# A change to a kernel

A Trainium2 kernel in raw Bass. Each change is traced through the code before it is run; then its result is given, and at the end why.

## The inputs

The reference program's inputs, by name, type and shape:

~~~text
x: float32 [4, 256, 128]
ctx_512: float32 [4, 1601, 64]
L0_attn_Wq: float32 [128, 256]
L0_attn_Wk: float32 [128, 256]
L0_attn_Wv: float32 [128, 256]
L0_attn_Wo: float32 [256, 128]
L0_xattn_Wk: float32 [128, 128]
L0_xattn_bk: float32 [128]
L0_xattn_Wq: float32 [128, 128]
L0_xattn_bq: float32 [128]
L0_xattn_Wv: float32 [128, 128]
L0_xattn_bv: float32 [128]
L0_xattn_Wck: float32 [64, 128]
L0_xattn_bck: float32 [128]
L0_xattn_Wcq: float32 [128, 128]
L0_xattn_bcq: float32 [128]
L0_xattn_Wcv: float32 [64, 128]
L0_xattn_bcv: float32 [128]
L0_xattn_Wp: float32 [128, 128]
L0_xattn_bp: float32 [128]
L0_ffn_gate_W: float32 [8, 128]
L0_ffn_W_gate: float32 [8, 512, 128]
L0_ffn_W_up: float32 [8, 512, 128]
L0_ffn_W_down: float32 [8, 128, 512]
L1_attn_w_qkv: float32 [3072, 128]
L1_attn_w_fproj: float32 [64, 32]
L1_attn_b_fproj: float32 [64]
L1_attn_w_out: float32 [128, 1024]
L1_attn_b_out: float32 [128]
L1_xattn_ln1_g: float32 [128]
L1_xattn_ln1_b: float32 [128]
L1_xattn_ln2_g: float32 [128]
L1_xattn_ln2_b: float32 [128]
L1_xattn_a1_wq: float32 [16, 128, 32]
L1_xattn_a1_wk: float32 [16, 128, 32]
L1_xattn_a1_wv: float32 [16, 128, 32]
L1_xattn_a1_li1_w: float32 [512, 128]
L1_xattn_a1_li1_b: float32 [128]
L1_xattn_a1_lnx_g: float32 [128]
L1_xattn_a1_lnx_b: float32 [128]
L1_xattn_a1_lny_g: float32 [128]
L1_xattn_a1_lny_b: float32 [128]
L1_xattn_a1_ln3_g: float32 [128]
L1_xattn_a1_ln3_b: float32 [128]
L1_xattn_a1_li2_w: float32 [128, 512]
L1_xattn_a1_li2_b: float32 [512]
L1_xattn_a1_li3_w: float32 [512, 128]
L1_xattn_a1_li3_b: float32 [128]
L1_xattn_a2_wq: float32 [16, 128, 32]
L1_xattn_a2_wk: float32 [16, 64, 32]
L1_xattn_a2_wv: float32 [16, 64, 32]
L1_xattn_a2_li1_w: float32 [512, 128]
L1_xattn_a2_li1_b: float32 [128]
L1_xattn_a2_lnx_g: float32 [128]
L1_xattn_a2_lnx_b: float32 [128]
L1_xattn_a2_lny_g: float32 [64]
L1_xattn_a2_lny_b: float32 [64]
L1_xattn_a2_ln3_g: float32 [128]
L1_xattn_a2_ln3_b: float32 [128]
L1_xattn_a2_li2_w: float32 [128, 512]
L1_xattn_a2_li2_b: float32 [512]
L1_xattn_a2_li3_w: float32 [512, 128]
L1_xattn_a2_li3_b: float32 [128]
L1_ffn_centroids: float32 [8, 128]
L1_ffn_ln_g: float32 [8, 128]
L1_ffn_ln_b: float32 [8, 128]
L1_ffn_w1: float32 [8, 512, 128]
L1_ffn_b1: float32 [8, 512]
L1_ffn_w2: float32 [8, 128, 512]
L1_ffn_b2: float32 [8, 128]
~~~

## The kernel

This version passes the check below. Parts that the changes do not touch are left out, as marked.

~~~python
import itertools
from contextlib import ExitStack
import numpy as np
import concourse.bass as bass
from concourse import mybir
F32 = mybir.dt.float32
BF16 = mybir.dt.bfloat16
ALU = mybir.AluOpType
ACT = mybir.ActivationFunctionType
AX = mybir.AxisListType
P = 128
B = 4
# ... lines 13 to 15 left out
T_CTX = 1601
KT_CTX = -(-T_CTX // P)
TAIL = T_CTX - (KT_CTX - 1) * P
NT = B * N // P
H = 16
BH = B * H
# ... lines 22 to 26 left out
ONES = float(np.frombuffer(np.array([0x3F803F80], np.uint32).tobytes(), np.float32)[0])
# ... lines 28 to 37 left out
    def at(self, n):
        return n + self.base
# ... lines 40 to 45 left out
    at, n = {}, 0
    for name, w in widths:
        at[name] = (n, w)
# ... lines 49 to 75 left out
def stage_setup(nc, k, ctx, d):
# ... lines 77 to 95 left out
    for name in ("loaded", "filled", "vfilled", "mm", "read", "mm2", "act", "pool", "vec",
# ... lines 97 to 99 left out
                 "values0", "values1", "added", "divided", "inverted", "out",
# ... lines 101 to 112 left out
    with nc.Block() as block:
# ... lines 114 to 117 left out
        def _(g):
            f = sems["filled"]
# ... lines 120 to 142 left out
    sems["filled"].passed(16)
def stage_norm(nc, k, src, dst, gain=None, shift=None):
    vec, act = k.sems["vec"], k.sems["act"]
# ... lines 146 to 222 left out
class Scratch:
# ... lines 224 to 256 left out
    def load_pairs(self, sp, sem, dst, s, G, low):
        R, D = self.R, self.D
        if self.thin:
            for n, part in enumerate(self.part):
                v = self.ap[part][bass.ds(s * (G * D), G * D), :].rearrange("(g two d) t -> two d g t", two=2, g=G // 2)
                row = n * D + (2 if n * D >= low else 0)
                for half in range(2):
                    sp.dma_start(dst[64 * half + row:64 * half + row + D, :, :], v[half]).then_inc(sem.s, 16)
            return
        v = self.ap[0].rearrange("r s t -> (r s) t")[bass.ds(s * (G * R), G * R), :].rearrange(
            "(g two r) t -> two r g t", two=2, g=G // 2)
        for half in range(2):
            at = 64 * half
            sp.dma_start(dst[at:at + low, :, :], v[half][0:low]).then_inc(sem.s, 16)
            sp.dma_start(dst[at + low + 2:at + 2 + R, :, :], v[half][low:R]).then_inc(sem.s, 16)
# ... lines 272 to 287 left out
        self.G = P // self.DP
# ... lines 289 to 296 left out
    mm, read, act, vec, pool = (k.sems[n] for n in ("mm", "read", "act", "vec", "pool"))
# ... lines 298 to 303 left out
    before = []
# ... lines 305 to 399 left out
def stage_attention(nc, k, name, T, scale, mask, qs, ks, vals, out):
    cross = T == T_CTX
    fp32 = qs.exact
    dt = F32 if fp32 else BF16
    passes, R, G, DP = qs.passes, qs.R, vals.G, vals.DP
    paired = cross and passes == 1 and R == 48
    SR = 64 if fp32 else 32 if paired else 96
    NSH = 1 if fp32 else 2
    RS = R if fp32 or paired else SR
    KR = R + NSH
    GC = G // 2 if paired else G
    ident = k.ident if fp32 else k.identb
    NS = BH // G
    KT = KT_CTX if cross else 2
    NBUF = 4
# ... lines 415 to 431 left out
    (scores, scores_read, negmax, shift_t, shift_in, st_ready, exp_done, probs_used, out_read,
     masked, vec, filled, divided, inverted) = (k.sems[n] for n in (
         "scores", "scores_read", "negmax", "shift_t", "shift_in", "st_ready", "exp_done", "probs_used",
         "out_read", "masked", "vec", "filled", "divided", "inverted"))
    ops = [k.sems["ops%d" % n] for n in range(NBUF)]
    arrived = [k.sems["values%d" % n] for n in range(2)]
    NDMA = 12 if paired else qs.loads + ks.loads
# ... lines 439 to 442 left out
    vfilled = k.sems["vfilled"]
    with ExitStack() as ctx:
        def sb(n, shape, dtype=F32):
            return ctx.enter_context(nc.sbuf_tensor(name + "_" + n, shape, dtype))
        TOP = 64 + KR if paired else SR + NSH
        qb = sb("qb", [TOP, NBUF, passes, GC, N], dt)
        kflat = sb("kb", [TOP, NBUF * passes * GC * T], dt)
        kb = kflat[:, :].rearrange("p (n a g t) -> p n a g t", n=NBUF, a=passes, g=GC)
        qz = sb("qz", [TOP, NBUF, GC, N], dt) if paired else None
# ... lines 452 to 458 left out
        def ones_of_k(r):
            return kflat[r:r + NSH, :].bitcast(F32)
        def rows_of(p, shifted):
            return SR + NSH if shifted and p == 0 else (RS if p == 0 else R)
# ... lines 463 to 472 left out
        with nc.Block() as block:
            @block.sync
            def _(sp):
                def load_qk(s, buf):
                    if paired:
                        qs.load_pairs(sp, ops[buf], qz[:, buf, :, :], s, G, SR)
                        ks.load_pairs(sp, ops[buf], kb[:, buf, 0, :, :], s, G, SR)
                        qs.load_pairs(sp, ops[buf], qb[:, buf, 0, :, :], s, G, SR)
                        return
                    for dst, scr in ((qb, qs), (kb, ks)):
                        scr.load(sp, ops[buf], dst[:, buf, :, :, :], s, G)
# ... lines 484 to 496 left out
                if RS > R:
                    sp.wait_ge(filled.s, filled.at(NF))
                    sp.wait_ge(vfilled.s, vfilled.at(NVF))
# ... lines 500 to 506 left out
            def _(pe):
                def score_slot(s, buf, j):
                    if j == 0:
                        pe.wait_ge(ops[buf].s, (s - buf) * (16 * NDMA // NBUF) + (16 * NDMA + ops[buf].base))
# ... lines 511 to 518 left out
                    for g in range(g0, g0 + ng):
                        o = bank[:, (g - g0) * n:(g - g0 + 1) * n]
                        if paired:
                            at, gg = 64 * (g % 2), g // 2
                            ins = pe.matmul(o, qz[at:at + KR, buf, gg, qt * P:(qt + 1) * P],
                                            kb[at:at + KR, buf, 0, gg, k0:k0 + n], start=True, stop=True)
                            continue
                        r = rows_of(0, False)
                        ins = pe.matmul(o, qb[0:r, buf, 0, g, qt * P:(qt + 1) * P], kb[0:r, buf, 0, g, k0:k0 + n],
# ... lines 528 to 541 left out
                def transposed_scores(s, buf, grp):
# ... lines 543 to 547 left out
                    for kt in groups[grp]:
                        rows = tile_rows(kt)
                        for g in range(G):
                            c, q0 = st_columns(g, kt)
                            o = banks[0:rows, c:c + N - q0]
                            if paired:
                                at, gg = 64 * (g % 2), g // 2
                                ins = pe.matmul(o, kb[at:at + KR, buf, 0, gg, kt * P:kt * P + rows],
                                                qb[at:at + KR, buf, 0, gg, :], start=True, stop=True)
                                continue
                            for p in range(passes):
                                r = rows_of(p, True)
                                ins = pe.matmul(o, kb[0:r, buf, p, g, kt * P:kt * P + rows],
                                                qb[0:r, buf, p, g, q0:N], start=(p == 0), stop=(p == passes - 1))
# ... lines 562 to 625 left out
                pe.wait_ge(filled.s, filled.at(NF))
                pe.wait_ge(vfilled.s, vfilled.at(NVF))
# ... lines 628 to 638 left out
            def _(v):
# ... lines 640 to 675 left out
                def invert(s, buf, piece):
# ... lines 677 to 681 left out
                    if piece == PIECES - 1:
                        ins.then_inc(inverted.s, 1)
# ... lines 684 to 695 left out
                if RS > R:
                    for r in (32, 64):
                        v.memset(kb[r:r + 32, :, :, :, :], 0.0).then_inc(vfilled.s, 1)
                if RS > R or paired:
                    v.memset(ones_of_k(SR), ONES).then_inc(vfilled.s, 1)
# ... lines 701 to 706 left out
            def _(a):
                def shift(s, buf):
                    a.wait_ge(shift_t.s, (s + 1) + shift_t.base)
                    for g in range(0, G, 2):
                        to = (qb[32 * g + SR:32 * g + SR + NSH, buf, 0, :, :] if paired
                              else qb[SR:SR + NSH, buf, 0, g:g + 2, :])
# ... lines 713 to 715 left out
                def step(s, buf, more=True):
# ... lines 717 to 727 left out
                    a.wait_ge(divided.s, (s - 1) + divided.base)
# ... lines 729 to 736 left out
            def _(g_):
                if folded:
                    g_.memset(sums[:, :, 0:N], 0.0).then_inc(filled.s, 1)
                    g_.wait_ge(filled.s, filled.at(1))
                if RS > R:
                    for r in (32, 64):
                        g_.memset(qb[r:r + 32, :, :, :, :], 0.0).then_inc(filled.s, 1)
                if paired:
                    for r in (SR, 64 + SR):
                        g_.memset(qz[r:r + NSH, :, :, :], 0.0).then_inc(filled.s, 1)
                    g_.memset(ones_of_k(64 + SR), ONES).then_inc(filled.s, 1)
                if RS == R and not paired:
                    g_.memset(kb[SR:SR + NSH, :, 0, :, :] if fp32 else ones_of_k(SR), 1.0 if fp32 else ONES).then_inc(
                        filled.s, 1)
                g_.wait_ge(filled.s, filled.at(NF))
                def masks(s, buf):
                    keep = k.keep_kq[:, :].unsqueeze(1).broadcast_to([P, G, P])
                    for kt in range(2):
                        ring = (buf * NG + kt) % 2
                        g_.wait_ge(exp_done.s, (s * NG + (kt + 1)) + exp_done.base)
                        g_.wait_ge(probs_used.s, (s * NG + (kt - 1)) + probs_used.base)
                        i = prob[:, ring, :].rearrange("p (g n) -> p g n", g=G)
                        g_.tensor_tensor(pm[:, ring, kt, :, :], i[:, :, kt * P:(kt + 1) * P], keep,
                                         ALU.mult).then_inc(masked.s, 1)
                def divide(s, buf):
                    g_.wait_ge(inverted.s, (s + 1) + inverted.base)
                    g_.tensor_tensor(out[:, bass.ds(s * N, N)], sums[:, buf % 2, 0:N], sums[:, buf % 2, N:2 * N],
                                     ALU.mult).then_inc(divided.s, 1)
                def both(s, buf, more=True):
                    if mask == "after" and more:
                        masks(s + 1, (buf + 1) % NBUF)
                    divide(s, buf)
                if mask == "after":
                    masks(0, 0)
                rounds(g_, NS - NBUF, NBUF, both)
                for r in range(NBUF):
                    both(NS - NBUF + r, r, more=(r < NBUF - 1))
    for s_, n_ in [(scores, NS * NSL + 3 * folded), (scores_read, NS * NSL + 3 * folded), (negmax, NS),
                   (shift_t, NS), (shift_in, NS), (st_ready, NS * NG), (exp_done, NS * NG),
                   (probs_used, NS * NG), (out_read, NS), (divided, NS), (inverted, NS),
                   (masked, NS * NG if mask == "after" else 0), (vec, VI * NS), (filled, NF), (vfilled, NVF)] \
            + [(o, NS // NBUF * 16 * NDMA) for o in ops] + [(o, NS // 2 * 16 * NVD) for o in arrived]:
        s_.passed(n_)
def stage_long(nc, k, name, scale, qs, ks, vals, spare, out):
    NS, G, KT, NBUF, SLOTS, EARLY = BH // 4, 4, KT_CTX, 4, 16, 6
    SR, KR, LOADS = 32, 50, 36
    (scores, scores_read, negmax, shift_t, shift_in, st_ready, exp_done, probs_used, out_read, spread_t, logged, inverted,
     divided, vec, filled, vfilled, widened) = (k.sems[n] for n in (
         "scores", "scores_read", "negmax", "shift_t", "shift_in", "st_ready", "exp_done", "probs_used", "out_read", "mm2",
         "act", "inverted", "divided", "vec", "filled", "vfilled", "pool"))
    ops = [k.sems["ops%d" % n] for n in range(NBUF)]
    def tile_rows(t):
        return TAIL if t == KT - 1 else P
    def issued(n):
        return min(NS * SLOTS, SLOTS + min((n + EARLY) * SLOTS // KT, 3 * (n + 1) // 2 + 1))
    ring = [("shift", 0, 0)]
    for s in range(NS):
        for t in range(KT):
            ring += [("part", s * KT + t, h) for h in range(2)]
            if t == 1 and s > 0:
                ring.append(("spread", s - 1, 0))
            if t == KT - 2 and s + 1 < NS:
                ring.append(("shift", s + 1, 0))
    ring.append(("spread", NS - 1, 0))
    place = {unit: n for n, unit in enumerate(ring)}
    with ExitStack() as ctx:
        def sb(n, shape, dtype=F32):
            return ctx.enter_context(nc.sbuf_tensor(name + "_" + n, shape, dtype))
        qb = sb("qb", [64 + KR, NBUF, 2, N], BF16)
        qz = sb("qz", [64 + KR, NBUF, 2, N], BF16)
        kflat = sb("kb", [64 + KR, NBUF * 2 * T_CTX], BF16)
        kb = kflat[:, :].rearrange("p (n g t) -> p n g t", n=NBUF, g=2)
        vs = spare[:, 12 * N:12 * N + 2 * KT * P].rearrange("p (n t c) -> p n t c", n=2, t=KT)
        prob = spare[:, 0:12 * N].rearrange("p (n h c) -> p n h c", n=3, h=2)
        mxp = sb("mxp", [P, 2 * G, 4])
        mx = sb("mx", [P, 2 * G])
        negm = sb("negm", [P, 2, 2 * G, 2], BF16)
        sums = sb("sums", [P, 2, N])
        lg = sb("lg", [P, 2, N])
        inv = sb("inv", [P, 2, N])
        def bank(unit):
            return (4, 5, 7)[place[unit] % 3]
        with nc.Block() as block:
            @block.sync
            def _(sp):
                def keys_and_queries(s):
# ... lines 823 to 829 stand in the diff
                        sp.wait_ge(st_ready.s, st_ready.at(2 * s * KT))
                    keys_and_queries(s + 3)
                for n in range(NBUF):
                    sp.wait_ge(ops[n].s, ops[n].at(16 * LOADS * NS // NBUF))
# ... lines 834 to 841 stand in the diff
                def widen(s):
                    b, j = divmod(s, 4)
                    if s > 1:
                        g_.wait_ge(probs_used.s, probs_used.at((s - 1) * KT))
                    for rows, ts in ((P, slice(0, KT - 1)), (TAIL, slice(KT - 1, KT))):
                        g_.tensor_copy(vs[0:rows, s % 2, ts, :].rearrange("p t (g c) -> p t g c", g=G)[:, :, :, 0:8],
# ... lines 848 to 853 stand in the diff
                    g_.wait_ge(inverted.s, inverted.at(s + 1))
                    g_.tensor_tensor(out[:, s * N:(s + 1) * N], sums[:, s % 2, :], inv[:, s % 2, :],
                                     ALU.mult).then_inc(divided.s, 1)
            @block.tensor
            def _(pe):
                def free(unit):
                    if place[unit] < 3:
                        return
                    kind, n, h = ring[place[unit] - 3]
                    if kind == "part":
                        pe.wait_ge(exp_done.s, exp_done.at(2 * n + h + 1))
                    elif kind == "shift":
                        pe.wait_ge(shift_in.s, shift_in.at(2 * n + 2))
                    else:
                        pe.wait_ge(logged.s, logged.at(n + 1))
# ... lines 869 to 874 stand in the diff
                        pe.wait_ge(scores_read.s, scores_read.at(i - 1))
                    for h in range(2):
                        r = slice(64 * h, 64 * h + KR)
                        ins = pe.matmul(k.ps[:, i % 2 * 2 + h, 0:401], qz[r, s % NBUF, gg, qt * P:(qt + 1) * P],
                                        kb[r, s % NBUF, gg, c * 400:c * 400 + 401], start=True, stop=True)
                    ins.then_inc(scores.s, 1)
                def shift_rows(s):
                    unit = ("shift", s, 0)
                    free(unit)
                    pe.wait_ge(negmax.s, negmax.at(s + 1))
                    for g in range(G):
                        for qt in range(2):
                            c0 = g // 2 * N + qt * P
                            ins = pe.matmul(k.ps[32 * (g % 2):32 * (g % 2) + 2, bank(unit), c0:c0 + P],
                                            negm[:, s % 2, qt * G + g, :], k.identb[:, :], start=True, stop=True)
                    ins.then_inc(shift_t.s, 1)
                def transposed_scores(n):
                    s, t = divmod(n, KT)
                    rows = tile_rows(t)
                    if t == 0:
                        pe.wait_ge(shift_in.s, shift_in.at(2 * s + 2))
                    for h in range(2):
                        free(("part", n, h))
                    for gg in range(2):
                        for h in range(2):
                            r = slice(64 * h, 64 * h + KR)
                            ins = pe.matmul(k.ps[0:rows, bank(("part", n, h)), gg * N:(gg + 1) * N],
                                            kb[r, s % NBUF, gg, t * P:t * P + rows], qb[r, s % NBUF, gg, :],
                                            start=True, stop=True)
                            if gg == 1:
                                ins.then_inc(st_ready.s, 1)
                def weigh(n):
                    s, t = divmod(n, KT)
                    rows = tile_rows(t)
                    pe.wait_ge(exp_done.s, exp_done.at(2 * n + 2))
                    if t == 0:
                        pe.wait_ge(out_read.s, out_read.at(s))
                        pe.wait_ge(widened.s, widened.at(2 * s + 2))
                    for g in range(G):
                        ins = pe.matmul(k.ps[32 * g:32 * g + 32, 6, 0:N], vs[0:rows, s % 2, t, 32 * g:32 * g + 32],
                                        prob[0:rows, n % 3, g % 2, g // 2 * N:(g // 2 + 1) * N],
                                        start=(t == 0), stop=(t == KT - 1), skip_group_check=True)
                    ins.then_inc(probs_used.s, 1)
                def denominators(s):
                    unit = ("spread", s, 0)
                    free(unit)
                    pe.wait_ge(out_read.s, out_read.at(s + 1))
                    pe.matmul(k.ps[:, bank(unit), 0:N], k.spread[:, :], sums[:, s % 2, :],
                              start=True, stop=True).then_inc(spread_t.s, 1)
                pe.wait_ge(filled.s, filled.at(3))
                pe.wait_ge(vfilled.s, vfilled.at(1))
                for i in range(SLOTS):
                    plain_scores(i)
                shift_rows(0)
                done = SLOTS
                for n in range(NS * KT):
                    s, t = divmod(n, KT)
                    transposed_scores(n)
                    if t == 1 and s > 0:
                        denominators(s - 1)
                    if t == KT - 2 and s + 1 < NS:
                        shift_rows(s + 1)
                    while done < issued(n):
                        plain_scores(done)
                        done += 1
                    if n > 0:
                        weigh(n - 1)
                weigh(NS * KT - 1)
# ... lines 943 to 949 stand in the diff
                        gg, qt, c = j // 8, j // 4 % 2, j % 4
                        v.wait_ge(scores.s, scores.at(i + 1))
                        if j == 0 and s > 0:
                            v.wait_ge(vec.s, vec.at(2 * s - 1))
                        v.tensor_reduce(mxp[:, qt * G + 2 * gg:qt * G + 2 * gg + 2, c:c + 1],
                                        k.ps[:, i % 2 * 2:i % 2 * 2 + 2, 0:401], AX.X, ALU.max).then_inc(scores_read.s, 1)
                    v.wait_ge(scores_read.s, scores_read.at(SLOTS * (s + 1)))
                    v.tensor_reduce(mx[:, :], mxp[:, :, :], AX.X, ALU.max).then_inc(vec.s, 1)
                    v.wait_ge(vec.s, vec.at(2 * s + 1))
                    if s > 1:
                        v.wait_ge(shift_t.s, shift_t.at(s - 1))
                    high, low = negm[:, s % 2, :, 0], negm[:, s % 2, :, 1]
                    v.tensor_scalar(high, mx[:, :], -1.0, None, ALU.mult).then_inc(vec.s, 1)
                    v.wait_ge(vec.s, vec.at(2 * s + 2))
                    v.scalar_tensor_tensor(out=low, in0=mx[:, :], scalar=-1.0, in1=high,
# ... lines 965 to 970 stand in the diff
                    for h in range(2):
                        a.activation(qb[64 * h + SR:64 * h + SR + 2, s % NBUF, :, :].rearrange("p g n -> p (g n)"),
                                     k.ps[32 * h:32 * h + 2, bank(("shift", s, 0)), 0:2 * N],
                                     ACT.Copy).then_inc(shift_in.s, 1)
                def exponent(n, h):
                    rows = tile_rows(n % KT)
                    a.wait_ge(st_ready.s, st_ready.at(2 * n + h + 1))
                    if n > 2 and h == 0:
                        a.wait_ge(probs_used.s, probs_used.at(n - 2))
                    a.activation(prob[0:rows, n % 3, h, :], k.ps[0:rows, bank(("part", n, h)), :], ACT.Exp,
                                 scale=scale).then_inc(exp_done.s, 1)
                def results(s):
                    a.wait_ge(probs_used.s, probs_used.at((s + 1) * KT))
                    if s > 1:
                        a.wait_ge(divided.s, divided.at(s - 1))
                    a.activation(sums[:, s % 2, :], k.ps[:, 6, 0:N], ACT.Copy).then_inc(out_read.s, 1)
                def invert(s):
                    a.wait_ge(spread_t.s, spread_t.at(s + 1))
                    a.activation(lg[:, s % 2, :], k.ps[:, bank(("spread", s, 0)), 0:N], ACT.Ln).then_inc(logged.s, 1)
                    a.wait_ge(logged.s, logged.at(s + 1))
                    a.activation(inv[:, s % 2, :], lg[:, s % 2, :], ACT.Exp, scale=-1.0).then_inc(inverted.s, 1)
                for kind, n, h in ring:
                    if kind == "part":
                        exponent(n, h)
                        if h == 1 and n % KT == 0 and n > 0:
                            results(n // KT - 1)
                    elif kind == "shift":
                        shift(n)
                    else:
                        if n == NS - 1:
                            results(n)
# ... lines 1002 to 1008 stand in the diff
    mm2, vec = k.sems["mm2"], k.sems["vec"]
    nb = w.shape[1] // C
    with nc.Block() as block:
        @block.gpsimd
        def _(g):
            if bias is not None:
                g.tensor_tensor(k.x[:, :, :], k.x[:, :, :], bias.unsqueeze(1).broadcast_to([P, NT, C]),
                                ALU.add).then_inc(k.sems["pool"].s, 1)
        @block.tensor
        def _(pe):
            for t in range(NT):
                todo = [(o, j) for o in terms for j in range(nb)]
                for n, (o, j) in enumerate(todo):
                    c0 = ((t // 2) * nb + j) * N + (t % 2) * P
                    ins = pe.matmul(k.ps[:, t // 4, (t % 4) * P:(t % 4 + 1) * P], o[:, c0:c0 + P],
                                    w[:, j * C:(j + 1) * C], start=(n == 0), stop=(n == len(todo) - 1))
                if t % 4 == 3:
                    ins.then_inc(mm2.s, 1)
        @block.vector
        def _(v):
            if bias is not None:
                v.wait_ge(k.sems["pool"].s, k.sems["pool"].at(1))
            for half in range(2):
                v.wait_ge(mm2.s, mm2.at(half + 1))
                xs = k.x[:, half * 4:half * 4 + 4, :].rearrange("p t c -> p (t c)")
                v.tensor_tensor(xs, k.ps[:, half, :], xs, ALU.add).then_inc(vec.s, 1)
    mm2.passed(2)
    vec.passed(2)
    if bias is not None:
        k.sems["pool"].passed(1)
def stage_project_rotary(nc, k, w1, wf, q, kk, vv, spare):
    mm, mm2, act, vec, turn, pool = (k.sems[n] for n in ("mm", "mm2", "act", "vec", "read", "pool"))
    units = [(which, j, c) for which in "qk" for j in range(8) for c in range(2)]
    vunits = [(t, half) for t in range(NT) for half in range(2)]
    U, DEEP = len(units), 3
    alone = [u % 3 == 2 for u in range(U)]
    done_by_pool = [sum(1 + alone[i] for i in range(u + 1)) for u in range(U)]
    done_by_vec = [sum(not alone[i] for i in range(u + 1)) for u in range(U)]
    with ExitStack() as ctx:
        fenc = ctx.enter_context(nc.sbuf_tensor("fenc", [P, N], F32))
        turned = spare[:, 0:DEEP * 1024].rearrange("p (n r c) -> p n r c", n=DEEP, r=2)
        with nc.Block() as block:
            @block.tensor
            def _(pe):
                pe.matmul(k.ps[:, 7, 0:N], sub(wf, WF, "fp", 32), sub(wf, WF, "fourier", 32),
                          start=True, stop=True).then_inc(mm.s, 1)
            @block.scalar
            def _(a):
                a.wait_ge(mm.s, mm.at(1))
                a.activation(fenc[:, :], k.ps[:, 7, 0:N], ACT.Identity,
                             bias=sub(k.col, COL, "fp")).then_inc(act.s, 1)
        mm.passed(1)
        act.passed(1)
        def place(u):
            which, j, c = units[u]
            o = (q if which == "q" else kk)[:, j, c * 512:(c + 1) * 512]
            return o, o.rearrange("p (b n) -> p b n", b=2)
        f3 = fenc[:, :].unsqueeze(1).broadcast_to([P, 2, N])
        with nc.Block() as block:
            @block.tensor
            def _(pe):
                for u, (which, j, c) in enumerate(units):
                    if u > 1:
                        pe.wait_ge(turn.s, turn.at(2 * (u - 1)))
                    for r, suffix in enumerate(("", "r")):
                        a0 = W1[which + suffix][0] + j * P
                        ins = pe.matmul(k.ps[:, (u % 2) * 2 + r, :], w1[:, a0:a0 + P],
                                        k.xT[:, c * 512:(c + 1) * 512], start=True, stop=True)
                    ins.then_inc(mm.s, 1)
                    if u % 2 == 1:
                        n = u // 2
                        t, half = vunits[n]
                        if n >= 4:
                            pe.wait_ge(act.s, act.at(n - 3))
                        a0 = W1["v"][0] + half * 512
                        pe.matmul(k.ps[:, 4 + n % 4, :], k.xT[:, t * P:(t + 1) * P], w1[:, a0:a0 + 512],
                                  start=True, stop=True).then_inc(mm2.s, 1)
            @block.vector
            def _(v):
                def join(u):
# ... lines 1089 to 1130 left out
def stage_wide(nc, k, name, scale, q, kk, vv, spare, out):
    NS, D = B * 8, 64
    (scores, scores_read, negmax, shift_t, shift_in, st_ready, exp_done, probs_used, sums_used, out_read, logged, inverted,
     divided, added, vec) = (k.sems[n] for n in (
         "scores", "scores_read", "negmax", "shift_t", "shift_in", "st_ready", "exp_done", "probs_used", "mm2", "out_read",
         "act", "inverted", "divided", "pool", "vec"))
    with ExitStack() as ctx:
# ... lines 1138 to 1140 left out
        both = spare[:, 14 * N:18 * N].rearrange("p (s h n) -> p s h n", s=2, h=2)
# ... lines 1142 to 1149 left out
        def at(s):
            return s // 8, s % 8
# ... lines 1152 to 1161 left out
        with nc.Block() as block:
# ... lines 1163 to 1235 left out
            def _(a):
# ... lines 1237 to 1250 left out
                def results(s):
                    a.wait_ge(sums_used.s, sums_used.at(s + 1))
                    if s > 1:
                        a.wait_ge(divided.s, divided.at(s - 1))
                    a.activation(sums[:, s % 2, N:2 * N], k.ps[:, 6, N:2 * N], ACT.Ln).then_inc(logged.s, 1)
                    a.activation(sums[:, s % 2, 0:N], k.ps[:, 6, 0:N], ACT.Copy).then_inc(out_read.s, 1)
                    a.wait_ge(logged.s, logged.at(s + 1))
                    a.activation(inv[:, s % 2, :], sums[:, s % 2, N:2 * N], ACT.Exp, scale=-1.0).then_inc(inverted.s, 1)
# ... lines 1259 to 1266 left out
            def _(g_):
# ... lines 1268 to 1273 left out
                def divide(s):
                    g_.wait_ge(inverted.s, inverted.at(s + 1))
                    g_.wait_ge(out_read.s, out_read.at(s + 1))
                    g_.tensor_tensor(out[:, s * N:(s + 1) * N], sums[:, s % 2, 0:N], inv[:, s % 2, :],
                                     ALU.mult).then_inc(divided.s, 1)
# ... lines 1279 to 1283 left out
    for s_, n_ in ((scores, 2 * NS), (scores_read, 2 * NS), (negmax, NS), (shift_t, NS), (shift_in, NS), (st_ready, NS),
                   (exp_done, NS), (probs_used, NS), (sums_used, NS), (out_read, NS), (logged, NS), (inverted, NS),
                   (divided, NS), (added, NS), (vec, NS)):
        s_.passed(n_)
def stage_project_resident(nc, k, units, vsrc, vw, vv):
    mm, act, vec = (k.sems[n] for n in ("mm", "act", "vec"))
# ... lines 1290 to 1322 left out
def stage_narrow(nc, k, name, scale, q, kk, vv, out):
    NS, G, D = B * 4, 4, 32
    (scores, scores_read, negmax, shift_t, shift_in, st_ready, exp_done, probs_used, out_read, logged, inverted, divided,
     masked, vec) = (k.sems[n] for n in (
         "scores", "scores_read", "negmax", "shift_t", "shift_in", "st_ready", "exp_done", "probs_used", "out_read", "act",
         "inverted", "divided", "masked", "vec"))
    with ExitStack() as ctx:
# ... lines 1330 to 1351 left out
        with nc.Block() as block:
# ... lines 1353 to 1414 left out
            def _(v):
# ... lines 1416 to 1438 left out
                def divide(s):
                    v.wait_ge(inverted.s, inverted.at(s + 1))
                    v.wait_ge(out_read.s, out_read.at(s + 1))
                    v.tensor_tensor(out[:, s * N:(s + 1) * N], sums[:, s % 2, 0:N], inv[:, s % 2, :],
                                    ALU.mult).then_inc(divided.s, 1)
# ... lines 1444 to 1455 left out
            def _(a):
# ... lines 1457 to 1467 left out
                def results(s):
                    a.wait_ge(probs_used.s, probs_used.at(s + 1))
                    if s > 1:
                        a.wait_ge(divided.s, divided.at(s - 1))
                    a.activation(sums[:, s % 2, N:2 * N], k.ps[:, 6, N:2 * N], ACT.Ln).then_inc(logged.s, 1)
                    a.activation(sums[:, s % 2, 0:N], k.ps[:, 6, 0:N], ACT.Copy).then_inc(out_read.s, 1)
                    a.wait_ge(logged.s, logged.at(s + 1))
                    a.activation(inv[:, s % 2, :], sums[:, s % 2, N:2 * N], ACT.Exp, scale=-1.0).then_inc(inverted.s, 1)
# ... lines 1476 to 1482 left out
    for s_, n_ in ((scores, 2 * NS), (scores_read, 2 * NS), (negmax, NS), (shift_t, NS), (shift_in, NS), (st_ready, NS),
                   (exp_done, NS), (probs_used, NS), (out_read, NS), (logged, NS), (inverted, NS),
                   (divided, NS), (masked, 2 * NS), (vec, NS)):
# ... lines 1486 to 1519 left out
class ContextRows:
# ... lines 1521 to 1524 left out
        self.loaded, self.cleared, self.turned, self.kept, self.vec, self.act = (
            k.sems[n] for n in ("rows_in", "rows_cleared", "rows_turned", "rows_kept", "rows_vec", "rows_act"))
        self.rows = sb("rows", [P, B, KT_CTX, CC])
        self.square = sb("square", [P, KT_CTX, CC])
        self.both = sb("both", [P, 2, KT_CTX, 2 * CC])
# ... lines 1530 to 1533 left out
    def load(self, sp):
        sp.wait_ge(self.cleared.s, self.cleared.at(1))
        for b in range(B):
            src = self.source[b * T_CTX:(b + 1) * T_CTX, :]
            sp.dma_start(self.rows[:, b, 0:KT_CTX - 1, :], src[0:T_CTX - TAIL, :].rearrange(
                "(t p) c -> p t c", p=P)).then_inc(self.loaded.s, 16)
            sp.dma_start(self.rows[0:TAIL, b, KT_CTX - 1, :], src[T_CTX - TAIL:T_CTX, :]).then_inc(self.loaded.s, 16)
# ... lines 1541 to 1594 left out
def stage_cross(nc, k, name, scale, cT, wk, wv, srcT, wq, q, qh, ql, both, out):
    NS = B * 4
    G = 4
    W = KT_CTX * P
    turns = Turns(NS, KT_CTX)
    (scores, scores_read, made, taken, negmax, st_ready, exp_done, probs_used, out_read, logged, inverted, divided,
     split, vec, added, asked, copied, parted, stored, first, first_read) = (k.sems[n] for n in (
         "scores", "scores_read", "shift_t", "shift_in", "negmax", "st_ready", "exp_done", "probs_used", "out_read",
         "act", "inverted", "divided", "pool", "vec", "added", "mm", "mm2", "filled", "wrote0", "masked",
         "read"))
    ops = [k.sems["ops%d" % n] for n in range(2)]
# ... lines 1606 to 1620 left out
    with ExitStack() as ctx:
        def sb(n, shape, dtype=F32):
            return ctx.enter_context(nc.sbuf_tensor(name + "_" + n, shape, dtype))
        k32 = sb("k32", [P, 4, T_CTX])
        kh = sb("kh", [P, T_CTX], BF16)
        kl = sb("kl", [P, T_CTX], BF16)
        kb = sb("kb", [96, 2, G, T_CTX], BF16)
        qb = sb("qb", [96, 2, G, N], BF16)
# ... lines 1629 to 1648 left out
        with nc.Block() as block:
            @block.tensor
            def _(pe):
# ... lines 1652 to 1659 left out
                def ring(slot):
# ... lines 1661 to 1669 left out
                    if kind == "max":
                        qt, g, c = n // 16, n // 4 % 4, n % 4
                        if n == 0:
                            pe.wait_ge(ops[s % 2].s, ops[s % 2].at(16 * NDMA * ((s - 1) // 2 + 1)))
                        pe.matmul(bank[:, 0:401], qb[:, s % 2, g, qt * P:(qt + 1) * P], kb[:, s % 2, g, c * 400:c * 400 + 401],
# ... lines 1675 to 1825 left out
            def _(a):
# ... lines 1827 to 1856 left out
                def results(s):
                    a.wait_ge(probs_used.s, probs_used.at((s + 1) * STEPS))
                    if s > 1:
                        a.wait_ge(divided.s, divided.at(s - 1))
                    a.activation(sums[:, s % 2, N:2 * N], k.ps[:, 6, N:2 * N], ACT.Ln).then_inc(logged.s, 1)
                    a.activation(sums[:, s % 2, 0:N], k.ps[:, 6, 0:N], ACT.Copy).then_inc(out_read.s, 1)
                    a.wait_ge(logged.s, logged.at(s + 1))
                    a.activation(inv[:, s % 2, :], sums[:, s % 2, N:2 * N], ACT.Exp, scale=-1.0).then_inc(inverted.s, 1)
# ... lines 1865 to 1884 left out
            def _(g_):
                def halves(s):
                    g_.wait_ge(taken.s, taken.at(turns.made_at["key", s, 3] + 1))
                    if s > 1:
                        g_.wait_ge(ops[(s - 1) % 2].s, ops[(s - 1) % 2].at(16 * NDMA * ((s - 2) // 2 + 1)))
# ... lines 1890 to 1892 left out
                def divide(s):
                    g_.wait_ge(inverted.s, inverted.at(s + 1))
                    g_.wait_ge(out_read.s, out_read.at(s + 1))
                    o = (batch(s) * 4 + part(s)) * N
                    g_.tensor_tensor(out[:, o:o + N], sums[:, s % 2, 0:N], inv[:, s % 2, :],
                                     ALU.mult).then_inc(divided.s, 1)
# ... lines 1899 to 1928 left out
            def _(sp):
# ... lines 1930 to 1933 left out
                def queries(s):
                    cols = slice(batch(s) * N, (batch(s) + 1) * N)
                    for q_part, n in ((qh, 0), (qh, 1), (ql, 2)):
                        for g in range(G):
                            sp.dma_start(qb[32 * n:32 * n + 32, s % 2, g, :], q_part[32 * g:32 * g + 32, part(s), cols]).then_inc(
                                ops[s % 2].s, 16)
                def keys(s):
                    for k_part, n, count in ((kh, 0, 1), (kl, 1, 2), (kh, 2, 2)):
                        sp.wait_ge(split.s, split.at(2 * s - 2 + count))
                        for g in range(G):
                            sp.dma_start(kb[32 * n:32 * n + 32, s % 2, g, :], k_part[32 * g:32 * g + 32, :]).then_inc(
                                ops[s % 2].s, 16)
# ... lines 1946 to 1957 left out
                for n in range(2):
                    sp.wait_ge(ops[n].s, ops[n].at(16 * NDMA * (NS // 2 - 1 + n)))
    for s_, n_ in ((scores, 32 * (NS - 1)), (scores_read, 32 * (NS - 1)), (first, 16), (first_read, 16), (made, 9 * NS), (taken, 9 * NS), (negmax, NS),
                   (st_ready, STEPS * NS), (exp_done, STEPS * NS), (probs_used, STEPS * NS), (out_read, NS),
                   (logged, NS), (inverted, NS), (divided, NS), (added, len(ADDED) * NS), (split, 2 * (NS - 1)), (vec, 2 * NS),
                   (ops[0], 16 * NDMA * (NS // 2 - 1)), (ops[1], 16 * NDMA * (NS // 2)),
# ... lines 1964 to 1977 left out
    kmm, vmm, act, vec, pool, read = (k.sems[n] for n in ("mm", "mm2", "act", "vec", "pool", "read"))
# ... lines 1979 to 2068 left out
    mm, vec = k.sems["mm"], k.sems["vec"]
# ... lines 2070 to 2083 left out
    mm, vec, act = k.sems["mm"], k.sems["vec"], k.sems["act"]
# ... lines 2085 to 2168 left out
    vec = k.sems["vec"]
# ... lines 2170 to 2204 left out
    mm, mm2, read, act, vec = (k.sems[n] for n in ("mm", "mm2", "read", "act", "vec"))
# ... lines 2206 to 2370 left out
    mm, mm2, act, vec = (k.sems[n] for n in ("mm", "mm2", "act", "vec"))
# ... lines 2372 to 2419 left out
    vec, act = k.sems["vec"], k.sems["act"]
# ... lines 2421 to 2437 left out
def decoder(nc, d, out):
    k = K()
    with ExitStack() as whole:
# ... lines 2441 to 2455 left out
        with ExitStack() as ctx:
            w0 = sb_in(ctx, "w0", [P, W0_N])
            wc0 = sb_in(ctx, "wc0", [P, WC0_N])
            cT0 = sb_in(ctx, "cT0", [P, B * T_CTX])
# ... lines 2460 to 2474 left out
            with ExitStack() as c2:
# ... lines 2476 to 2478 left out
                qc, kc = Scratch(nc, "qc", 8, N, "q", thin=True), Scratch(nc, "kc", 8, T_CTX, "k", thin=True)
# ... lines 2480 to 2486 left out
                stage_context(nc, k, "c0", sub(wc0, WC0, "ck"), sub(wc0, WC0, "cv"), col("xck"),
                              row("xcv"), kc, vc, cT0, T_CTX)
# ... lines 2489 to 2525 left out
        with ExitStack() as ctx:
# ... lines 2527 to 2533 left out
            for unit in ("a1", "a2"):
# ... lines 2535 to 2542 left out
                with ExitStack() as c2:
                    oo = sb_in(c2, unit + "o", [P, BH // 4 * N])
                    if unit == "a1":
                        qs, ks, vv = (sb_in(c2, unit + n, shape) for n, shape in (
# ... lines 2547 to 2550 left out
                        units = [(wx[:, a0 + j * P:a0 + (j + 1) * P], src, c, dst[:, j, :])
                                 for a0, src, dst in ((qa, k.xT, qs), (ka, yT, ks)) for j in range(4) for c in range(2)]
                        stage_project_resident(nc, k, units, yT, sub(wx, WX, "v"), vv)
                        stage_narrow(nc, k, "t" + unit, 32 ** -0.5, qs, ks, vv, oo)
# ... lines 2555 to 2677 left out
~~~

## The check

Each version is built for the chip and then run in the instruction-level simulator with its race detector on. The run must end, and the outputs must be finite and agree with the reference within bounds. A version can fail by a data race, a semaphore race, a deadlock, NaN or inf, wrong values, a read of memory that it has not written, or a refusal by the build. The simulator fills memory that was never written with NaN and refuses most reads of bytes that still belong to an earlier tile. The race detector takes semaphore waits and drains, with what follows from them, as order. Queue order serves between TensorE's matmuls and transposes, except in the row-tile case below; on another engine it does not order a compute instruction's write after an earlier compute instruction's read, whatever the distance. It also counts as data races, when nothing orders them, two engines on one PSUM bank and 32-partition quadrant, reads included; two matmuls from different row tiles of one tiling mode into one bank and quadrant; and two Pool instructions in which different Q7 cores both read or both write the same 16 partitions, the cores being counted from each operand's start partition. A wait on an engine's compute instruction covers its earlier compute instructions. Most reads of SBUF or PSUM bytes last written under another tensor's name are refused, padding included.

## Change 1, to the kernel above

~~~diff
--- before.py
+++ after.py
@@ -823,7 +823,9 @@
                     qs.load_pairs(sp, ops[s % NBUF], qz[:, s % NBUF, :, :], s, G, SR)
                     ks.load_pairs(sp, ops[s % NBUF], kb[:, s % NBUF, :, :], s, G, SR)
                     qs.load_pairs(sp, ops[s % NBUF], qb[:, s % NBUF, :, :], s, G, SR)
-                for s in range(3):
+                qs.load_pairs(sp, ops[0], qz[:, 0, :, :], 0, G, SR)
+                qs.load_pairs(sp, ops[0], qb[:, 0, :, :], 0, G, SR)
+                for s in range(1, 3):
                     keys_and_queries(s)
                 for s in range(NS - 3):
                     if s > 0:
@@ -834,8 +836,8 @@
             @block.gpsimd
             def _(g_):
                 for r in (SR, 64 + SR):
-                    g_.memset(qz[r:r + 2, :, :, :], 0.0).then_inc(filled.s, 1)
-                g_.memset(kflat[64 + SR:64 + SR + 2, :].bitcast(F32), ONES).then_inc(filled.s, 1)
+                    g_.memset(qz[r:r + 2, 0, :, :], 0.0).then_inc(filled.s, 1)
+                g_.memset(kflat[64 + SR:64 + SR + 2, 0:2 * T_CTX].bitcast(F32), ONES).then_inc(filled.s, 1)
                 g_.wait_ge(filled.s, filled.at(3))
                 g_.memset(vs[:, :, :, :], 1.0).then_inc(filled.s, 1)
                 g_.wait_ge(filled.s, filled.at(4))
@@ -848,6 +850,11 @@
                                        vals[0:rows, b, ts, 32 * j:32 * j + 32].rearrange(
                                            "p t (g c) -> p t g c", g=G)).then_inc(widened.s, 1)
                 widen(0)
+                g_.wait_ge(widened.s, widened.at(2))
+                for r in (SR, 64 + SR):
+                    g_.memset(qz[r:r + 2, 1:NBUF, :, :], 0.0).then_inc(filled.s, 1)
+                g_.memset(kflat[64 + SR:64 + SR + 2, 2 * T_CTX:].bitcast(F32), ONES).then_inc(filled.s, 1)
+                g_.wait_ge(filled.s, filled.at(7))
                 for s in range(NS):
                     if s + 1 < NS:
                         widen(s + 1)
@@ -869,6 +876,9 @@
                 def plain_scores(i):
                     s, j = divmod(i, SLOTS)
                     gg, qt, c = j // 8, j // 4 % 2, j % 4
+                    if i == SLOTS:
+                        pe.wait_ge(filled.s, filled.at(7))
+                        pe.wait_ge(vfilled.s, vfilled.at(2))
                     if j == 0:
                         pe.wait_ge(ops[s % NBUF].s, ops[s % NBUF].at(16 * LOADS * (s // NBUF + 1)))
                     if i > 1:
@@ -943,7 +953,8 @@
                 denominators(NS - 1)
             @block.vector
             def _(v):
-                v.memset(kflat[SR:SR + 2, :].bitcast(F32), ONES).then_inc(vfilled.s, 1)
+                v.memset(kflat[SR:SR + 2, 0:2 * T_CTX].bitcast(F32), ONES).then_inc(vfilled.s, 1)
+                v.memset(kflat[SR:SR + 2, 2 * T_CTX:].bitcast(F32), ONES).then_inc(vfilled.s, 1)
                 for s in range(NS):
                     for j in range(SLOTS):
                         i = s * SLOTS + j
@@ -965,6 +976,7 @@
                                            op0=ALU.mult, op1=ALU.subtract).then_inc(negmax.s, 1)
             @block.scalar
             def _(a):
+                ks.load_pairs(a, ops[0], kb[:, 0, :, :], 0, G, SR)
                 a.preload_act_table_set(EXP_LN)
                 def shift(s):
                     a.wait_ge(shift_t.s, shift_t.at(s + 1))
@@ -1002,7 +1014,7 @@
                         invert(n)
     for s_, n_ in ((scores, NS * SLOTS), (scores_read, NS * SLOTS), (negmax, NS), (shift_t, NS), (shift_in, 2 * NS),
                    (st_ready, 2 * NS * KT), (exp_done, 2 * NS * KT), (probs_used, NS * KT), (out_read, NS), (spread_t, NS),
-                   (logged, NS), (inverted, NS), (divided, NS), (vec, 2 * NS), (filled, 4), (vfilled, 1),
+                   (logged, NS), (inverted, NS), (divided, NS), (vec, 2 * NS), (filled, 7), (vfilled, 2),
                    (widened, 2 * NS)) + tuple((o, 16 * LOADS * NS // NBUF) for o in ops):
         s_.passed(n_)
 def stage_output(nc, k, terms, w, bias):
~~~

### Trace

1. The diff in order.
- Sync: slot 0 loads only `qz` and `qb` on `ops[0]`; `keys_and_queries` now covers s = 1, 2.
- Pool, first part: `qz` and `kflat` fills (rows 32, 96; rows 96:98) shrink to buffer 0.
- Pool, second part: after `widen(0)` it waits `widened.at(2)`, fills buffers 1..3 with three more `filled` increments, and waits `filled.at(7)`.
- Tensor: at i == 16 it waits `filled.at(7)` and `vfilled.at(2)`.
- Vector: the fill of `kflat[32:34]` becomes two, with two `vfilled` increments.
- Scalar: `ks.load_pairs(a, ops[0], kb[:, 0, :, :], 0, G, SR)` before the table preload.
- Totals: `filled` 4 to 7, `vfilled` 1 to 2.

2. Load count. Can PE's `ops[0].at(16 * LOADS)` be met early or never? `LOADS` is 36 for three `load_pairs` calls, so 12 DMAs each. With R = 48 and D = 8 there are six parts times two halves, which gives 12. Sync issues 24 and Scalar issues 12, so 36 * 16 = 576. Nothing is missing.

3. Two queues on one semaphore. The Trainium skill's DMA page warns that an intermediate value says nothing about which transfer has landed when several share a semaphore. Here the wait asks for all 576. Could a later load fill the count? The next user of `ops[0]` is s = 4, issued in the loop at s = 1 after `st_ready.at(2 * 1 * KT)` = 26. PE reaches that value only after tile 12 of slot 0, and `plain_scores(0)` waited for 576 before it. So the second group of increments is ordered after the first wait, and the totals at the end stay 576 * 4 per buffer.

4. The Scalar DMA itself. `load_pairs` uses only its first argument's `dma_start` and `sem.s`, so `a` fits. The DMA page allows plain copies from ACT. Source rows are `ks.ap[part]`, destination rows are n * 8, plus 2 from 32 on: 0..31 and 34..49, and 64 higher for the second half. The fills touch 32, 33, 96, 97. No byte is shared between DMA and fills.
Is the DRAM source complete when ACT issues? The Sync side also has no wait inside this block before its first load, so completion comes from before the block. The producing lines are left out. The printed block structure gives Pool (`vals`) and Sync (`ks`) their inputs at block entry alike, so entry ordering is not something that only Sync has.

5. Slot 4 reuses kb buffer 0, first written by the ACT queue. Is the overwrite ordered? ACT's loads reach 576, PE waits, the matmuls run, `st_ready` reaches 26, and Sync issues. Reads and the earlier write are both covered. PE's plain scores of slot 0 are issued before tile 0, so they are covered by a wait on a later PE instruction.

6. Ranges of the split fills. kflat's width is 4 * 2 * 1601 = 12808 bf16. The first piece is 0:3202, which is 1601 F32 words. The second starts at byte 6404, a multiple of 4, and has 9606 elements, or 4803 words. `kb` is "p (n g t)", so buffer 0 is exactly columns 0:3202. `qz[.., 0]` and `qz[.., 1:4]` also partition the tensor. Every row of `kb` and `qz` that a K = 50 matmul reads in r = 0:50 and 64:114 has a writer: DMA, Vector (32:34) or Pool (96:98), and Pool for `qz`.

7. First use of buffer 0. PE waits `filled.at(3)` and `vfilled.at(1)` before `plain_scores(0)`. Can increments other than the first three meet 3? Pool's fourth increment follows its own `g_.wait_ge(filled.s, filled.at(3))`, so no. Vector's two increments come from one engine; the skill's PSUM page calls its queue strict FIFO, and the second raises the count to 2 only after the first. `at(1)` therefore shows the buffer 0 fill.

8. First use of buffers 1..3. After the 16 initial scores and `shift_rows(0)`, n = 0: `transposed_scores(0)` reads buffer 0 only, then `issued(0)` = 16 + min(6 * 16 // 13, 2) = 18. So `plain_scores(16)` runs, with s = 1, j = 0, and i == SLOTS places both waits ahead of its matmul. Everything in buffer 1 and beyond comes later in PE's program: transposed tiles of slot 1 begin at n = 13, buffer 2 at i = 32. One-time waits cover all of them. Buffer 0 at slot 4 keeps its constant rows because the loads skip them. `qb` constant rows still come from `shift`, and `shift_in.at(2 * s + 2)` precedes their read.

9. Can `filled.at(7)` hang PE? Pool needs 3, the `vs` memset to 4, `widen(0)` (no `probs_used` wait at s = 0), `widened.at(2)` from its two copies, then three fills: 3 + 1 + 3 = 7. None of these waits on PE. Pool's loop afterwards needs `inverted`, which depends on PE far later. Vector's second fill waits for nothing. No cycle forms.

10. Q7 cores. The fills start at partitions 32 and 96, counted from the operand, so core 0 writes groups that `vs` and `widen` (start 0) write with cores 2 and 6. The GPSIMD page says consecutive Pool instructions do not form a barrier between cores. Are both edges of the new group fenced? Before it stands `widened.at(2)`, which covers both copies and, through `filled.at(4)`, the `vs` memset. After it stands `filled.at(7)`, ahead of `widen(1)`. Inside the group, the starts 32, 96, 96 all use core 0, and the two at 96 share that core. Both sides hold.

11. Neighbours on Vector and Scalar. Vector goes from fills on `kflat` to `tensor_reduce` into `mxp`, a different tensor. Scalar goes on to the preload, then `shift(0)` writing `qb` rows 32, 33, 96, 97 of buffer 0; Sync's qb load avoids those rows. No engine operand is new in kind, and no tensor grows.

12. Closing counts. `filled` 7 and `vfilled` 2 match the increments in steps 7 and 9, so later bases stay right; PE waits for both full values.

13. Weighing. Riskiest is the key load on ACT's queue into buffer 0; the full wait `ops[s % NBUF].at(16 * LOADS * (s // NBUF + 1))` closes its read, and `st_ready.at(26)` closes its reuse. Next is the late fill of buffers 1..3, closed by the i == SLOTS waits. What remains uncertain is the left-out producer of `ks` in DRAM. The forecast is a pass.

Verdict before the run: it passes the check (chance of passing: 90 in 100).

### Result

The version passed the check.

## Why change 1 passed

A near version failed with a data race:

~~~text
RaceCondition: Serialization hazard (Pool instruction with Q7 core 2 writing SBUF partitions 32-47 then Pool instruction with Q7 core 0 writing SBUF partitions 32-47): the earlier instruction is Pool instruction #95 and engine Pool is only synchronized with Pool instructions through #93 when the current instruction issues; two Q7 cores both reading, or both writing, the same 16 SBUF partitions at the same time can corrupt data and hang the Pool engine (seen on trn2 hardware). Make the Pool engine wait for the earlier instruction's completion before it issues the current one.
Earlier instruction:
[cut]
~~~

From that version to this one:

~~~diff
--- before.py
+++ after.py
@@ -851,7 +851,9 @@
                                            "p t (g c) -> p t g c", g=G)).then_inc(widened.s, 1)
                 widen(0)
+                g_.wait_ge(widened.s, widened.at(2))
                 for r in (SR, 64 + SR):
                     g_.memset(qz[r:r + 2, 1:NBUF, :, :], 0.0).then_inc(filled.s, 1)
                 g_.memset(kflat[64 + SR:64 + SR + 2, 2 * T_CTX:].bitcast(F32), ONES).then_inc(filled.s, 1)
+                g_.wait_ge(filled.s, filled.at(7))
                 for s in range(NS):
                     if s + 1 < NS:
~~~

The easiest place to break is the Pool engine's late fill of buffers 1 to 3. `widen(0)` writes `vs` from partition 0, so core 2 writes partitions 32-47. The fill of `qz[r:r + 2, 1:NBUF, :, :]` with r = 32 starts at 32, so core 0 writes that same group. The rule, from the check and the message, is that two Pool instructions in which different cores write the same 16 partitions need a wait, even on different tensors. The GPSIMD page agrees that consecutive Pool instructions are no barrier between cores.

The near version lacks both added waits. Its message gives core 2 then core 0 on partitions 32-47, with #95 as the earlier instruction and waits only through #93. Likely #93 is the `vs` memset covered by `filled.at(4)`, and #95 the second, 65-row copy of `widen(0)`. The passing version's `g_.wait_ge(widened.s, widened.at(2))` covers both copies before the fill.

The other edge is the fills at starts 32 and 96 (core 0 on 32-47 and on 96-111) before `widen(1)`, whose full-height copy uses cores 2 and 6 there. `g_.wait_ge(filled.s, filled.at(7))` closes it; no run shown here lacks only that wait. On PE, the waits at `i == SLOTS` stand before the first read of buffer 1.

The trace in hindsight. The forecast was right. Step 10 decided it: it found core 0 against cores 2 and 6 and named both waits, though step 13 ranked the key load on Scalar's queue as the riskier access. The recounts hold: 3 * 12 = 36 loads and 576 increments, `st_ready` 26, `issued(0)` = 18, 3202 and 9606 elements, `filled` 3 + 1 + 3 = 7. Step 4 rested on left-out lines for the producer of `ks` and argued from the block structure; the pass settles in the simulator that the Scalar queue's load is ordered after it, but settles nothing about the chip.

To carry over. When Pool fills that start at partition 32 or 96 are moved next to Pool work that starts at partition 0, count the cores from each start partition and look for a wait on completion before and after the moved group, even where the tensors differ.
